# A change to a kernel

A Trainium2 kernel in raw Bass for eight cores. Each change is traced through the code before it is run; then its result is given, and at the end why.

## The inputs

From the reference program:

~~~python
kernel_name = 'mk_recurrent_d2_jaxref_1024_1cded3'
~~~

The reference program's inputs, by name, type and shape, before any split over the cores:

~~~text
L0_attn_x: float32 [8, 2048, 1024]
L0_attn_Wq: float32 [16, 64, 1024]
L0_attn_bq: float32 [16, 64]
L0_attn_Wk: float32 [16, 64, 1024]
L0_attn_bk: float32 [16, 64]
L0_attn_Wv: float32 [16, 64, 1024]
L0_attn_bv: float32 [16, 64]
L0_ffn_w_gate: float32 [2816, 1024]
L0_ffn_w_up: float32 [2816, 1024]
L0_ffn_w_down: float32 [1024, 2816]
L1_attn_norm_w: float32 [1024]
L1_attn_A_w: float32 [1024, 1024]
L1_attn_A_b: float32 [1024]
L1_attn_B_w: float32 [1024, 1024]
L1_attn_C_w: float32 [1024, 1024]
L1_attn_D_w: float32 [1024, 1024]
L1_attn_out_w: float32 [1024, 1024]
L1_attn_out_b: float32 [1024]
L1_ffn_norm_weight: float32 [1024]
L1_ffn_gate_w: float32 [8, 1024]
L1_ffn_w1: float32 [8, 2048, 1024]
L1_ffn_b1: float32 [8, 2048]
L1_ffn_w2: float32 [8, 1024, 2048]
L1_ffn_b2: float32 [8, 1024]
~~~

## The kernel

This version passes the check below. Parts that the changes do not touch are left out, as marked.

~~~python
import itertools
import numpy as np
import ml_dtypes
import concourse.bass as bass
import concourse.mybir as mybir
from concourse.bass_types import AP
from concourse.bass_utils import run_bass_kernel_spmd
F32 = mybir.dt.float32
BF16 = mybir.dt.bfloat16
I32 = mybir.dt.int32
I16 = mybir.dt.int16
AF = mybir.ActivationFunctionType
ALU = mybir.AluOpType
AX = mybir.AxisListType
B, S, D = 8, 2048, 1024
NT = S // 128
ND = D // 128
# ... lines 18 to 23 left out
KB = 1024
# ... lines 25 to 54 left out
def run_block(nc, sems, narrative):
    with nc.Block() as block:
        @block.sync
        def _(e):
            narrative(Prog("sync", e, sems))
        @block.gpsimd
        def _(e):
            narrative(Prog("gpsimd", e, sems))
        @block.tensor
        def _(e):
            narrative(Prog("tensor", e, sems))
        @block.vector
        def _(e):
            narrative(Prog("vector", e, sems))
        @block.scalar
        def _(e):
# ... lines 71 to 73 left out
SEM_NAMES = ["sx0", "sx1", "sw0", "sw1", "sw2", "sw3", "gw0", "gw1", "gw2",
             "gw3", "gpd", "sac", "sb2", "ted", "ved", "sed", "std0", "std1",
             "stx0", "stx1", "pod", "scs", "zfs", "lxc", "bvs", "xls", "sls",
             "wdl", "tls", "zls", "zst", "tst", "tris", "obrs"]
SEM_GROUPS = {"rings": 8, "wfs": 4, "ows": 2, "xts": 8, "xrs": 3, "b2s": 2, "oss": 2, "gas": 4,
              "fin": 4, "wqs": 10, "lxs": 5, "lxg": 4, "wls": 3, "wss": 2, "sos": 2, "wgs": 6,
              "x1l": 2, "x1w": 2}
SEM_NAMES += [f"{g}{i}" for g, n in SEM_GROUPS.items() for i in range(n)]
class _NSWrap:
# ... lines 83 to 85 left out
    def alloc_sbuf_tensor(self, name, shape, dtype, **kw):
        return self._nc.alloc_sbuf_tensor(self._pfx + name, shape, dtype, **kw)
# ... lines 88 to 100 left out
def done_by(inst, ctr, n=1):
    inst.then_inc(ctr.h, n)
    return (ctr, ctr.bump(n))
def after(eng, *tokens):
    for t in tokens:
        if t is not None:
            eng.wait_ge(t[0].h, t[1])
def make_consts(nc):
# ... lines 109 to 142 left out
    for n in ("rstd", "c0", "a1", "c1", "a2", "c2", "rq", "m1", "m2", "mx", "wt1", "wt2"):
# ... lines 144 to 150 left out
    const("ps2", [128, NT], I32)
    const("cnt", [128, 1], F32)
    const("cry", [128, 4], F32)
    const("flag", [128, 1], I32)
    return cs, cur[0]
CAP = 640
# ... lines 157 to 163 stand in the diff
    x_h = dram["x1"]
    w_h = dram["wabcd_t"]
    o_h = dram["out"]
    xs_h = dram["xs"]
    os_h = dram["os"]
    w1_h = dram["w1T"]
# ... lines 170 to 174 left out
    mv, bst, rstd, c0, a1, c1, a2, c2, rq = (cs[n] for n in (
        "mv", "bs1", "rstd", "c0", "a1", "c1", "a2", "c2", "rq"))
    nn, sq, rr, lg, pw, mneg = (cs[n] for n in ("nn", "sq", "rr", "lg", "pw", "mneg"))
    m1, m2, mx, wt1, wt2, ps1, ps2, cnt, flag = (cs[n] for n in (
        "m1", "m2", "mx", "wt1", "wt2", "ps1", "ps2", "cnt", "flag"))
    W8 = NT * NE
    def place(name, shape, dtype, off):
        return nc.alloc_sbuf_tensor_at(pfx + name, shape, dtype, offset=off)
    zTa = big
    hTa = big + 32 * KB
    ra = big + 64 * KB
    qa = big + 128 * KB
    assert qa + 64 * KB <= SBUF_END, qa + 64 * KB
    zT = place("zT", [128, NT * D], BF16, zTa)
    hT = place("hT", [128, ND * S], BF16, hTa)
    tall = place("tall", [128, NT * D], BF16, big + 132 * KB)
    ta, oh1, oh2, rk = (place(n, [128, W8], F32, qa + 64 * KB + 512 * i)
                        for i, n in enumerate(("ta", "oh1", "oh2", "rk")))
    msk = place("msk", [128, W8], BF16, qa + 66 * KB)
    obr = place("obr", [1, D], BF16, qa + 62 * KB)
    ring = [place(f"ring{i}", [128, 4096], BF16, ra + 8 * KB * (3, 4, 5, 6, 7, 0, 1, 2)[i])
            for i in range(8)]
    hTe = place("hTe", [128, 16 * CAP], BF16, qa)
    b2b = [place(f"b2b{i}", [128, D], F32, qa + (20 + 4 * i) * KB) for i in range(2)]
    ost = [place(f"ost{i}", [128, D], F32, qa + (28 + 4 * i) * KB) for i in range(2)]
    xTe = [place(f"xTe{i}", [128, ND * CAP], BF16, qa + (46 - 10 * i) * KB)
           for i in range(2)]
    xrow = [place(f"xrow{i}", [128, D], BF16, qa + (56 + 2 * i) * KB) for i in range(3)]
    def gate_set(tag, goff, woff, foff):
        gs = {}
        for k, n in enumerate("abcd"):
            gs[n] = [place(f"g{n}{tag}{i}", [128, 512], F32,
                           goff + (4 * k + 2 * i) * KB) for i in range(2)]
        gs["wb"] = [place(f"wb{tag}{i}", [128, 4 * D], BF16, o) for i, o in enumerate(woff)]
        gs["wf"] = [place(f"wf{tag}{i}", [128, D], F32, o) for i, o in enumerate(foff)]
        return gs
# ... lines 211 to 220 stand in the diff
    xt2 = [place(f"xt2{i}", [128, D], F32, zTa + i * 4 * KB) for i in range(4)]
    ot = [place(f"ot{i}", [128, D], F32, zTa + (16 + i * 4) * KB) for i in range(4)]
    owT = [place(f"owT{i}", [128, ND * D // 2], BF16, qa + (36 + 18 * i) * KB)
           for i in range(2)]
    def b3(t, n, w):
        b = t[:]
        return AP(b.tensor, b.offset, [list(b.ap[0]), [1, n], [0, w]])
    def r3(t):
        return t[:].rearrange("p (t e) -> p t e", e=NE)
    def rc3(k):
        b = rcs[:]
        return AP(b.tensor, b.offset + k * NE, [list(b.ap[0]), [0, NT], [1, NE]])
# ... lines 233 to 235 left out
    def start(p, bank, fb_free, bufs, k_nw2, k_id, k_pw):
        V, A, T, G, Y = p.ve, p.se, p.te, p.gp, p.sy
# ... lines 238 to 241 left out
        k_tri = done_by(G.dma_start(out=tri[:], in_=dram["tri"].ap()), p.tris, 16)
# ... lines 243 to 245 left out
        k_gw = done_by(V.tensor_tensor(
            gws[:].rearrange("p (j e) -> p j e", e=NE),
            gwf[:].rearrange("p (j e) -> p j e", e=NE), b3(nw2a, ND, NE),
            ALU.mult), p.ved)
# ... lines 250 to 256 left out
        def norm(t, x_, k_x1, k_x1f):
# ... lines 258 to 265 left out
            V.tensor_scalar(mneg[:, 0:1], mean, -1.0, None, ALU.mult)
            V.tensor_scalar(rr[:, 0:1], var, 1e-5, None, ALU.add)
# ... lines 268 to 270 left out
            V.tensor_tensor(sq[:, 1:2], var, sq[:, 0:1], ALU.mult)
            V.drain()
            V.tensor_scalar(rr[:, 1:2], sq[:, 1:2], 1e-5, None, ALU.add)
            V.tensor_scalar(rr[:, 2:3], sq[:, 1:2], 1e-6, None, ALU.add)
            k = done_by(V.tensor_scalar(rr[:, 3:4], sq[:, 1:2], 1e-5, None, ALU.add), p.ved)
            after(G, k, k_pw)
            k = done_by(G.tensor_tensor(nn[:], rr[:], pw[:], ALU.pow), p.pod)
            yield
            after(A, k)
            def scaled(out, in_, by):
                return A.activation(out, in_, AF.Identity, scale=by)
            A.activation(rstd[:, col], nn[:, 0:1], AF.Identity, scale=1.0)
# ... lines 283 to 285 left out
            k = done_by(scaled(c0[:, col], mneg[:, 0:1], nn[:, 0:1]), p.sed)
            after(A, k)
            scaled(c1[:, col], c0[:, col], nn[:, 1:2])
            k = done_by(scaled(c2[:, col], c0[:, col], nn[:, 2:3]), p.sed)
            after(A, k, k_ztr.get(t - 1))
            k_z = done_by(A.activation(zb[:], x_[:], AF.Identity, bias=c1[:, col],
                                       scale=a1[:, col]), p.sed)
            after(A, k_t.get(t - 1))
            k_x1f[t] = done_by(A.activation(xr[:], x_[:], AF.Identity, bias=c2[:, col],
                                            scale=a2[:, col]), p.sed)
            after(G, k_x1f[t], k_tst.get(t - 1), k_nw2 if t == 0 else None)
            k_t[t] = done_by(G.tensor_tensor(tb[:], xr[:], nw2b[:], ALU.mult), p.pod)
# ... lines 298 to 300 left out
            yield
# ... lines 302 to 313 left out
            yield
# ... lines 315 to 322 left out
            fb_free[b] = k_lg[t] = done_by(V.tensor_scalar(
                lg[:, t * NE:(t + 1) * NE], pq[b][:, 0:NE], rq[:, col], None, ALU.mult),
                p.ved)
            yield
        ab_tok = {}
# ... lines 328 to 331 left out
        def load_abcd(nk, w, gs, *room):
            i = wf_n.get(id(gs), 0)
            wf_n[id(gs)] = i + 1
            sl = i % len(gs["wf"])
            after(Y, wf_free.get((id(gs), sl)), *room)
            k_wf[nk, w] = sl, done_by(Y.dma_start(out=gs["wf"][sl][:], in_=w_h.ap()[nk, w]),
                                      p.wfs[sl], 16)
        def cast_abcd(nk, w, gs, *room):
            wb = gs["wb"][nk % len(gs["wb"])]
            sl, k = k_wf[nk, w]
            after(V, k, ab_free.get(nk - len(gs["wb"])), *room)
            wf_free[id(gs), sl] = ab_tok[nk, w] = done_by(V.tensor_tensor(
                wb[:, w * D:(w + 1) * D].rearrange("p (j n) -> p j n", j=ND),
                gs["wf"][sl][:].rearrange("p (j n) -> p j n", j=ND), b3(nwa, ND, 128),
                ALU.mult), p.ved)
        k_bank = {}
# ... lines 348 to 353 stand in the diff
            after(Y, k_zst[4 * c + 3], k_zst[4 * c + 2], *room)
# ... lines 355 to 366 stand in the diff
                    inst = T.matmul(bank[:], wb[:, w * D + j * 128: w * D + (j + 1) * 128],
                                    strided_ap(zT, ch * 4 * D + j * 128,
# ... lines 369 to 386 stand in the diff
                    else:
                        inst = A.activation(g_[:], bank[:], AF.Sigmoid)
# ... lines 389 to 395 stand in the diff
                    V.drain()
                    if nk < K0:
                        V.tensor_copy(cry[:, nk:nk + 1], carry[nk])
# ... lines 399 to 408 stand in the diff
        def load_piece():
            k = piece_next[0]
            if k >= 8 * NE:
                return
            piece_next[0] += 1
            e, i = k // 8, k % 8
            if k >= 8:
                after(G, piece_free[k - 8])
# ... lines 417 to 425 left out
                    [:, 4 * q:4 * q + 4, :]
            piece_tok[k] = done_by(G.dma_start(out=d_, in_=s_), sem, 16)
        l1 = L1()
        l1.norm = norm
        l1.k_bank = k_bank
        l1.load_z = load_z
# ... lines 432 to 439 stand in the diff
            after(Y, k_dn, k_lg[last], k_t[last], k_zst[last], k_zst[last - 1],
                  k_xst[last], k_xst[last - 1])
            for c in range(4):
                after(Y, k_tst[4 * c + 3])
                k_tl[c] = done_by(Y.dma_start(
                    out=tall[:, c * 4 * D:(c + 1) * 4 * D].rearrange("p (t d) -> p t d", t=4),
                    in_=dram["trow"].ap()[c * 512:(c + 1) * 512, :]
                    .rearrange("(t p) d -> p t d", p=128)), p.xts[4 + c], 16)
            after(G, k_dn)
            k_cast = done_by(G.dma_start(out=obr[:], in_=dram["outb_row"].ap()), p.obrs, 16)
            def top(src, one, best):
# ... lines 451 to 454 left out
                V.tensor_tensor(r3(rk), r3(rk), rc3(0), ALU.mult)
# ... lines 456 to 460 left out
            after(V, k_lg[last])
            top(lg, oh1, m1)
            V.scalar_tensor_tensor(ta[:], oh1[:], -1e30, lg[:], ALU.mult, ALU.add)
            V.drain()
            top(ta, oh2, m2)
            k_m = done_by(V.tensor_tensor(msk[:], oh1[:], oh2[:], ALU.add), p.ved)
# ... lines 467 to 475 stand in the diff
                                start=False, stop=(s == NT - 1))
            done_by(inst, p.ted)
            ctp = pq[6]
            for tc in range(NT):
                inst = T.matmul(ctp[:, 0:NE], ones[:], msk[:, tc * NE:(tc + 1) * NE],
                                start=(tc == 0), stop=(tc == NT - 1))
            k_rk = done_by(inst, p.ted)
            after(V, k_rk)
            V.tensor_scalar(ta[:], rkp[:, 0:W8], float(CAP), 1e6, ALU.is_ge, ALU.mult)
            V.tensor_tensor(r3(rk), rkp[:, 0:W8].rearrange("p (t e) -> p t e", e=NE),
                            rc3(1), ALU.add)
            V.tensor_reduce(cnt[:], ctp[:, 0:NE], axis=AX.X, op=ALU.max)
            V.drain()
            V.tensor_tensor(rk[:], rk[:], ta[:], ALU.add)
            V.tensor_scalar(flag[:], cnt[:], float(CAP), None, ALU.is_gt)
            V.drain()
            V.tensor_tensor(oh1[:], oh1[:], rk[:], ALU.mult)
            V.tensor_tensor(oh2[:], oh2[:], rk[:], ALU.mult)
            V.drain()
            V.tensor_reduce(m1[:], r3(oh1), axis=AX.X, op=ALU.add)
            V.tensor_reduce(m2[:], r3(oh2), axis=AX.X, op=ALU.add)
            V.drain()
            V.tensor_copy(ps1[:], m1[:])
            k_pos = done_by(V.tensor_copy(ps2[:], m2[:]), p.ved)
            last_slot = G.to_reg(SLOTS - 1)
            after(G, k_pos, k_fill)
            for tc in range(NT):
                after(G, k_tl[tc // 4])
                for ps in (ps1, ps2):
                    k_sc = done_by(G.indirect_dma_start(
# ... lines 506 to 513 stand in the diff
            V.tensor_scalar(wt1[:], wt2[:], 1.0, None, ALU.add)
            V.drain()
# ... lines 516 to 522 stand in the diff
            n_row = [0]
            blocks = [(e, blk) for e in range(NE) for blk in range(NBLK)]
            k_row = {}
            def load_rows():
                k = n_row[0]
                if k == len(blocks):
# ... lines 529 to 549 stand in the diff
            k_b2 = {}
            b2_free = {}
            def load_b2(e):
                after(Y, b2_free.get(e - 2), k_sc if e < 2 else None)
                k_b2[e] = done_by(Y.dma_start(
                    out=b2b[e % 2][:],
                    in_=b2_h.ap()[:, e * D:(e + 1) * D].partition_broadcast(128)),
# ... lines 557 to 566 stand in the diff
            k_mm2 = {}
            k_o = {}
            ost_n = [0]
            for e in range(NE):
                load_b2(e)
                if e == NE - 1:
                    k_room = xrow_free[(NE * NBLK - 1) % 3]
                    for w in (3, 1, 0, 2):
                        load_abcd(K0, w, g2nd, k_room)
                    for w in (3, 1, 0, 2):
                        cast_abcd(K0, w, g2nd, k_room)
                after(T, k_xT[e])
                for hc in range(16):
# ... lines 580 to 582 left out
                    after(T, k_bank.get(b), k_bank.get(b + 1))
# ... lines 584 to 591 left out
                    k_mm = done_by(inst, p.ted)
                    if hc % 4 == 3:
                        piece_free[e * 8 + hc // 4] = k_mm
                        load_piece()
                    after(A, k_mm, k_sc if e == 0 and hc == 0 else None)
                    k_bank[b] = k_bank[b + 1] = k_h[e] = done_by(A.activation(
                        hTe[:, hc * CAP:(hc + 1) * CAP].rearrange("p (n c) -> p n c", n=2),
                        two_banks(b), AF.Gelu, bias=b1s[:, e * 16 + hc: e * 16 + hc + 1]),
# ... lines 600 to 603 left out
                for blk in range(NBLK):
                    o_ = ost[ost_n[0] % 2]
                    k_o_free = k_o.get(ost_n[0] - 2)
                    for half in range(2):
                        b = 4 + (blk % 2) * 2 + half
                        after(T, k_mm2.get(b))
                        for hc in range(16):
                            inst = T.matmul(
                                pq[b][:],
                                hTe[:, hc * CAP + blk * 128: hc * CAP + (blk + 1) * 128],
                                ring[4 + hc // 4][:, (hc % 4) * D + half * 512:
                                                  (hc % 4) * D + (half + 1) * 512],
                                start=(hc == 0), stop=(hc == 15))
                        k_mm = done_by(inst, p.ted)
                        after(V, k_mm, k_b2[e])
                        if half == 0:
                            after(V, k_o_free, k_sc if e == 0 and blk == 0 else None)
                        k_mm2[b] = done_by(V.tensor_tensor(
                            o_[:, half * 512:(half + 1) * 512], pq[b][:],
                            b2b[e % 2][:, half * 512:(half + 1) * 512], ALU.add), p.ved)
                    s0 = e * CAP + blk * 128
                    after(Y, k_mm2[b])
# ... lines 626 to 628 left out
                    if e + 1 < NE:
                        turn_rows(e + 1, blk)
                        load_rows()
                b2_free[e] = k_mm2[b]
                for q in range(4):
                    piece_free[e * 8 + 4 + q] = k_mm
                for q in range(4):
                    load_piece()
# ... lines 637 to 687 stand in the diff
                k_ow[i] = done_by(G.dma_start(
# ... lines 689 to 700 stand in the diff
                if nk == ND - 2:
                    load_ow(0, ab_free[nk])
                    load_ow(1, ab_tok[ND - 1, 2])
            k_ab = ab_free[ND - 1]
            k_ps = {}
# ... lines 706 to 712 stand in the diff
                    k_x2[tc] = done_by(Y.dma_start(
                        out=xt2[tc % 4][:], in_=x_h.ap()[tc * 128:(tc + 1) * 128, :]),
                        p.xts[tc % 4], 16)
            for tc in range(3):
                load_x(tc)
# ... lines 718 to 730 stand in the diff
                        inst = T.matmul(pq[b][:], hT[:, j * S + tc * 128: j * S + (tc + 1) * 128],
                                        owT[j // 4][:, (j % 4) * D + half * 512: (j % 4) * D + (half + 1) * 512],
                                        start=False, stop=(j == ND - 1))
                    k_y = done_by(inst, p.ted)
                    after(V, k_y, k_n)
                    o_ = ot[r][:, half * 512:(half + 1) * 512]
                    k_ps[b] = done_by(V.tensor_tensor(o_, pq[b][:], o_, ALU.add), p.ved)
                V.drain()
                after(V, k_gy[tc])
                k_m = done_by(V.tensor_tensor(ot[r][:], ot[r][:], gy[:, tc * D:(tc + 1) * D],
                                              ALU.mult), p.ved)
                after(G, k_m, k_x2[tc])
                k_x2f[tc] = done_by(G.tensor_tensor(ot[r][:], ot[r][:], xt2[r][:], ALU.add),
                                    p.pod)
                after(Y, k_x2f[tc])
                k_st[tc] = done_by(Y.dma_start(out=o_h.ap()[tc * 128:(tc + 1) * 128, :],
                                               in_=ot[r][:]), p.fin[r], 16)
            after(Y, *(k_st[NT - 4 + i] for i in range(4)))
            return flag
        l1.rest = rest
# ... lines 751 to 753 left out
def make_l0(nc, dram, pq, psum, cs, big, make_l1_, pfx="a_"):
    x_h = dram["x"]
# ... lines 756 to 759 left out
    def place(name, shape, dtype, off):
        return nc.alloc_sbuf_tensor_at(pfx + name, shape, dtype, offset=off)
# ... lines 762 to 765 left out
    w_at = big
# ... lines 767 to 808 left out
    def narrative(p):
        V, A, T, G, Y = p.ve, p.se, p.te, p.gp, p.sy
        for t, h in ((ident, "ident"), (negm, "negm")):
            k_id = done_by(G.dma_start(out=t[:], in_=dram[h].ap()), p.gpd, 16)
# ... lines 813 to 817 left out
        for i, (n, g, col, w) in enumerate(pieces):
            k_w[n, g] = done_by(G.dma_start(
# ... lines 820 to 822 left out
            if (n, g) == ("v", 0):
                k_bv = done_by(G.dma_start(
# ... lines 825 to 830 left out
        def load_x(i):
# ... lines 832 to 834 left out
            k_ld[i] = done_by(Y.dma_start(out=(xf + [xt2])[n][:],
                                          in_=x_h.ap()[i * 128:(i + 1) * 128, :]), p.lxs[n], 16)
# ... lines 837 to 847 left out
        def bn(i):
# ... lines 849 to 856 left out
            k = done_by(V.tensor_scalar(ve0[:, i:i + 1], mv0[:, 2 * i + 1:2 * i + 2], 1e-5,
                                        None, ALU.add), p.ved)
            after(G, k, k_pw)
            k = done_by(G.tensor_tensor(rs0[:, i:i + 1], ve0[:, i:i + 1], pw[:, 0:1],
                                        ALU.pow), p.pod)
            yield
            after(V, k)
            k_st[i] = done_by(V.scalar_tensor_tensor(
                nm0[:, i:i + 1], mv0[:, 2 * i:2 * i + 1], -1.0, rs0[:, i:i + 1],
                ALU.mult, ALU.mult), p.ved)
# ... lines 867 to 882 left out
        def norm_tile(i):
            buf = (xf + [xt2])[x_buf(i)]
            after(A, k_ld[i], k_st[i], k_tr.get(i - 2))
            k_xf[i] = done_by(A.activation(xnb[i % 2][:], buf[:], AF.Identity,
                                           bias=nm0[:, i:i + 1], scale=rs0[:, i:i + 1]),
                              p.sed)
        def turn_tile(i):
# ... lines 890 to 892 left out
            assert c < 2 or all(tag in done for tag, _ in chunk_tasks(c - 2))
            after(T, k_xf[i], k_id if i == 0 else None)
            for j in range(ND):
                inst = T.transpose(bk[:, j * 128:(j + 1) * 128],
                                   xnb[i % 2][:, j * 128:(j + 1) * 128], ident[:])
                if j == 3:
                    yield
# ... lines 900 to 904 left out
            yield
        def qk_group(which, c, hp):
# ... lines 907 to 910 left out
            for j in range(ND):
# ... lines 912 to 915 left out
                if j % 2 == 1 and j < ND - 1:
                    yield
# ... lines 918 to 920 left out
            if which == "q":
                after(A, qk_last.get(c - 2))
                fb_free[b] = k_q[c, hp] = done_by(A.activation(
                    dst[:, hp * 512:(hp + 1) * 512], pq[b], AF.Identity,
                    bias=bqs[:, hp:hp + 1], scale=0.125), p.sed)
            else:
                fb_free[b] = k_k[c, hp] = done_by(A.activation(
                    dst[:, hp * S + c * 512: hp * S + (c + 1) * 512], pq[b], AF.Identity,
                    bias=bks[:, hp:hp + 1], scale=1.0), p.sed)
            yield
# ... lines 931 to 980 left out
        k_row = {}
# ... lines 982 to 1028 left out
        def x_norm(t):
            after(A, k_ld[t])
            k_xf[t] = done_by(A.activation(qb[2][:, 0:D], qb[2][:, 0:D], AF.Identity,
                                           bias=nm0[:, t:t + 1], scale=rs0[:, t:t + 1]), p.sed)
# ... lines 1033 to 1042 left out
        def load_unit(u):
            if u < len(units):
                src, w, _ = units[u]
# ... lines 1046 to 1049 left out
        def turn_unit(u, k):
            _, w, dst = units[u]
# ... lines 1052 to 1071 left out
        def quant_units():
            load_unit(0)
            load_unit(1)
            k_m = {}
# ... lines 1076 to 1123 left out
        gs = [bn(i) for i in range(4)]
# ... lines 1125 to 1315 left out
        l1 = new_l1(p, bank, fb_free, dict(zb=zb, zTt=zTt, tb=tb, xr=xr, nw2b=nw2b), k_nw2, k_id, k_pw)
# ... lines 1317 to 1320 left out
        k_hT = {}
        k_dn = {}
# ... lines 1323 to 1328 left out
        k_gs = {}
        k_xst = {}
        k_sbf = {}
        def x_turn(t):
# ... lines 1333 to 1340 left out
            fb_free[b] = k_xqT[t] = done_by(A.activation(xqT[t % 2][:], bk, AF.Identity,
                                                         scale=1.0), p.sed)
        def gate_up(t, s):
# ... lines 1344 to 1348 left out
            for half in range(2):
                after(T, k_h.get((half, s % 2)))
                for j in range(ND):
                    inst = T.matmul(pq[b + half][:, 0:w], xqT[t % 2][:, j * 128:(j + 1) * 128],
                                    strided_ap(wg, (2 * i0 + half) * D + j * 128,
# ... lines 1354 to 1356 left out
                if half == 0:
# ... lines 1358 to 1364 left out
            k_h[1, s % 2] = k_g[hf] = done_by(V.tensor_tensor(d_, pq[b + 1][:, 0:w], d_,
                                                              ALU.mult), p.ved)
        def h_turn(t, hf):
# ... lines 1368 to 1370 left out
            for c0, n in ((11 * hf, 8), (11 * hf + 8, 3)):
                b = bank()
                bk = pq[b].bitcast(BF16)
                for c in range(n):
                    o0 = (c0 + c - 11 * hf) * 128
# ... lines 1376 to 1378 left out
                after(A, k, k_dn.get(t - 1))
                fb_free[b] = k_hT[t] = done_by(A.activation(
                    hqT[:, c0 * 128:(c0 + n) * 128], bk[:, 0:n * 128], AF.Identity, scale=1.0),
                    p.sed)
        def tail_loads(t):
# ... lines 1384 to 1388 left out
            after(Y, k_x1f.get(t - 2), k_xst.get(t - 2))
            k_x1l[t] = done_by(Y.dma_start(out=x1t[t % 2][:],
                                           in_=x_h.ap()[t * 128:(t + 1) * 128, :]),
                               p.x1l[t % 2], 16)
        def down(t, half):
            after(T, k_hT[t], k_wd if t == 0 else None, k_gs.get(t - 1))
            for c in range(NI):
                inst = T.matmul(pq[4 + half], hqT[:, c * 128:(c + 1) * 128],
                                strided_ap(wd, half * 4 * FFN_I + c * 128,
                                           [[FFN_I, 4], [1, 128]]),
                                start=(c == 0), stop=(c == NI - 1))
            k_dn[t] = done_by(inst, p.ted)
        def gate_silu(t):
            after(A, k_dn[t], k_sg.get(t - 1))
            k_gs[t] = done_by(A.activation(gb[:], psum[:, 2048:3072], AF.Silu), p.sed)
        def residual(t):
            after(V, k_gs[t], k_sl[t])
            k_sbf[t] = k = done_by(V.tensor_tensor(gb[:], gb[:], sb[:], ALU.mult), p.ved)
            after(G, k, k_x1l[t])
            k_sg[t] = k_x1[t] = done_by(G.tensor_tensor(x1t[t % 2][:], x1t[t % 2][:], gb[:],
                                                        ALU.add), p.pod)
        def x1_store(t):
            after(Y, k_x1[t])
            k_xst[t] = done_by(Y.dma_start(out=x1_h.ap()[t * 128:(t + 1) * 128, :],
                                           in_=x1t[t % 2][:]), p.x1w[t % 2], 16)
        k_zero = done_by(G.memset(zt[:], 0.0), p.pod)
# ... lines 1415 to 1428 left out
        k_fill = None
        for t in range(NT):
            prev, more, done_, last_ = t > 0, t + 1 < NT, t > 1, t == NT - 1
            nrm = l1.norm(t - 2, x1t[t % 2], k_x1, k_x1f) if done_ else iter(())
            if done_:
                gate_silu(t - 2)
# ... lines 1435 to 1468 left out
            k_fill = zero_piece(t - 2) or k_fill
            next(nrm, None)
# ... lines 1471 to 1477 left out
            next(nrm, None)
# ... lines 1479 to 1487 left out
            next(nrm, None)
# ... lines 1489 to 1491 left out
            next(nrm, None)
            k_c[1] = quant_c(k, 1, HW)
        l1.k_bank.update({0: k_h[0, 0], 1: k_h[1, 0], 2: k_h[0, 1], 3: k_h[1, 1]})
        t = NT - 1
        gate_silu(t - 1)
# ... lines 1497 to 1505 left out
        l1.group(0, 0)
        nrm = l1.norm(t - 1, x1t[(t - 1) % 2], k_x1, k_x1f)
        next(nrm)
# ... lines 1509 to 1514 left out
        next(nrm)
        next(nrm)
        down(t, 1)
        next(nrm)
        gate_silu(t)
        residual(t)
        after(G, k_dn[t])
        for i in range(3):
            l1.load_piece()
        x1_store(t)
        l1.cast_w(1, 0)
        l1.cast_w(1, 2)
        l1.load_w(2, 3)
        l1.load_w(2, 1)
# ... lines 1529 to 1545 stand in the diff
    p.ve.bn_stats(stt[:, 6:12], xtile[:, 512:1024])
    p.ve.drain()
    p.ve.bn_aggr(stt[:, 12:14], stt[:, 0:12])
    p.ve.drain()
    p.ve.tensor_scalar(stt[:, 14:15], stt[:, 13:14], eps, None, ALU.add) \
        .then_inc(p.ved.h, 1)
# ... lines 1552 to 1558 left out
    p.ve.scalar_tensor_tensor(stt[:, 12:13], stt[:, 12:13], -1.0,
                              stt[:, 15:16], ALU.mult, ALU.mult) \
# ... lines 1561 to 1563 left out
    inst = p.se.activation(xn_out, xtile, AF.Identity,
                           bias=stt[:, 12:13], scale=stt[:, 15:16])
    if out2 is not None:
        inst = p.se.activation(out2, xtile, AF.Identity,
                               bias=stt[:, 12:13], scale=stt[:, 15:16])
    return inst
def make_l1_attn(nc, dram, pq, pfx="c_"):
    x_h = dram["x1"]
# ... lines 1572 to 1587 left out
    owT = nc.alloc_sbuf_tensor("owT", [128, ND * D], BF16)
# ... lines 1589 to 1592 left out
    obr = nc.alloc_sbuf_tensor("obr", [1, D], BF16)
# ... lines 1594 to 1603 left out
    def narrative(p):
# ... lines 1605 to 1612 left out
        for j in range(ND):
            p.gp.dma_start(out=owT[:, j * D:(j + 1) * D],
# ... lines 1615 to 1623 left out
        for (dst, row) in ((nwb, nwr), (obb, obr)):
            for vh in range(2):
# ... lines 1626 to 1633 left out
                p.se.activation(dst[:, vh * 512:(vh + 1) * 512], bank[:],
                                AF.Identity, scale=1.0).then_inc(p.sed.h, 1)
                se_bc.append(p.sed.bump())
# ... lines 1637 to 1644 left out
        for i in range(NT):
# ... lines 1646 to 1649 left out
            p.sy.dma_start(out=xt[sl][:], in_=x_h.ap()[i * 128:(i + 1) * 128, :]) \
# ... lines 1651 to 1657 left out
            se_xn.append(p.sed.bump())
# ... lines 1659 to 1667 left out
            p.ve.tensor_scalar(stt[:, 1:2], stt[:, 0:1], 1.0 / D, 1e-5,
                               ALU.mult, ALU.add).then_inc(p.ved.h, 1)
# ... lines 1670 to 1680 left out
            p.ve.tensor_tensor(tmp[:], xn1t[sl][:], nwb[:], ALU.mult) \
# ... lines 1682 to 1684 left out
            p.se.activation(xn2b[sl][:], tmp[:], AF.Identity,
                            scale=stt[:, 2:3]).then_inc(p.sed.h, 1)
# ... lines 1687 to 1689 left out
            ve_x2.append(p.ved.v)
# ... lines 1691 to 1699 left out
            te_tr.append(p.ted.bump())
# ... lines 1701 to 1704 left out
            ve_evac.append(p.ved.bump())
# ... lines 1706 to 1712 left out
        for nk in range(ND):
# ... lines 1714 to 1726 left out
            for w in range(4):
                for ch in range(4):
                    bank = pq[(w * 4 + ch) % 2]
                    if not (nk == 0 and w == 0 and ch < 2):
                        p.te.wait_ge(p.sed.h, se_ev[(w * 4 + ch - 2) % 100]
                                     if False else se_gprev2)
                    for j in range(ND):
                        inst = p.te.matmul(
                            bank[:],
                            wsl[sl][:, (w * ND + j) * 128:(w * ND + j + 1) * 128],
                            xn2T[:, j * S + ch * 512: j * S + (ch + 1) * 512],
# ... lines 1738 to 1741 left out
                    if w == 0:
                        p.se.wait_ge(p.ved.h, ve_dbprev) if ve_dbprev else None
                        p.se.activation(ga[:, ch * 512:(ch + 1) * 512], bank[:],
                                        AF.Sigmoid, bias=ab_sb[:, nk:nk + 1]) \
                            .then_inc(p.sed.h, 1)
                    elif w == 1:
                        p.se.activation(gb_[:, ch * 512:(ch + 1) * 512], bank[:],
                                        AF.Identity, scale=1.0).then_inc(p.sed.h, 1)
                    elif w == 2:
                        p.se.activation(gc[:, ch * 512:(ch + 1) * 512], bank[:],
                                        AF.Sigmoid).then_inc(p.sed.h, 1)
                    else:
                        p.se.activation(gd[:, ch * 512:(ch + 1) * 512], bank[:],
                                        AF.Sigmoid).then_inc(p.sed.h, 1)
# ... lines 1756 to 1765 left out
            p.ve.tensor_tensor(hT[:, nk * S:(nk + 1) * S], gc[:], hs_[:],
                               ALU.mult).then_inc(p.ved.h, 1)
# ... lines 1768 to 1771 left out
        for tc in range(NT):
            sl = tc % 2
            b0 = pq[2 + (tc % 2) * 2]
# ... lines 1775 to 1821 left out
def make_l1_ffn(nc, dram, pq, pfx="d_"):
    x_h = dram["x1"]
# ... lines 1824 to 1860 left out
    def narrative(p):
# ... lines 1862 to 1880 left out
        for vh in range(2):
# ... lines 1882 to 1887 left out
            p.se.activation(nwb[:, vh * 512:(vh + 1) * 512], bank[:],
                            AF.Identity, scale=1.0).then_inc(p.sed.h, 1)
# ... lines 1890 to 1895 left out
        for i in range(NT):
# ... lines 1897 to 1912 left out
            p.ve.tensor_scalar(stt[:, 1:2], stt[:, 0:1], 1.0 / D, 1e-6,
                               ALU.mult, ALU.add).then_inc(p.ved.h, 1)
# ... lines 1915 to 1929 left out
            p.se.activation(tb[sl][:], tmp[:], AF.Identity,
                            scale=stt[:, 2:3]).then_inc(p.sed.h, 1)
# ... lines 1932 to 1951 left out
        for tc in range(NT):
# ... lines 1953 to 1964 left out
            p.se.activation(gl[:, tc * NE:(tc + 1) * NE], bank[:, 0:NE],
                            AF.Identity, scale=1.0).then_inc(p.sed.h, 1)
# ... lines 1967 to 1969 left out
        for tc in range(NT):
# ... lines 1971 to 1996 left out
            p.ve.tensor_scalar(c8, c8, gsc[:, 12:13], None, ALU.mult) \
# ... lines 1998 to 2006 left out
        for e in range(NE):
# ... lines 2008 to 2014 left out
            for q in range(4):
# ... lines 2016 to 2025 left out
                w1qv.append((sq, sq.bump(16)))
# ... lines 2027 to 2035 left out
            for vh in range(2):
# ... lines 2037 to 2041 left out
                p.se.activation(b2b[:, vh * 512:(vh + 1) * 512], bank[:],
                                AF.Identity, scale=1.0).then_inc(p.sed.h, 1)
                se_b2prev = p.sed.bump()
            for hf in range(4):
# ... lines 2046 to 2048 left out
                for hc in range(NHC2):
# ... lines 2050 to 2067 left out
                    p.se.activation(
                        hTh[:, hc * 512:(hc + 1) * 512],
                        bank[:], AF.Gelu, bias=b1s[:, e * 16 + hc: e * 16 + hc + 1]) \
# ... lines 2071 to 2076 left out
                for tr in range(4):
                    tc = hf * 4 + tr
                    for dh in range(2):
# ... lines 2080 to 2100 left out
                        p.ve.scalar_tensor_tensor(a_sl, bank[:], ce, a_sl,
                                                  ALU.mult, ALU.add)
                        p.ve.drain()
                        p.ve.scalar_tensor_tensor(
                            a_sl, b2b[:, dh * 512:(dh + 1) * 512], ce, a_sl,
                            ALU.mult, ALU.add).then_inc(p.ved.h, 1)
# ... lines 2107 to 2116 left out
        for tc in range(NT):
# ... lines 2118 to 2123 left out
            p.sy.dma_start(out=xt[sl][:], in_=x_h.ap()[tc * 128:(tc + 1) * 128, :]) \
# ... lines 2125 to 2144 left out
            p.ve.tensor_tensor(otb[sl][:], s1b[sl][:], tdst, ALU.mult)
            p.ve.drain()
            p.ve.tensor_tensor(otb[sl][:], xt[sl][:], otb[sl][:], ALU.add) \
# ... lines 2148 to 2173 left out
def build_fused():
# ... lines 2175 to 2186 left out
    base = nc.sbuf_base
    narrC = make_l1_attn(nc, dram, pq)
    nc.sbuf_base = base
    narrD = make_l1_ffn(nc, dram, pq)
    nc.sbuf_base = base
    cs, big = make_consts(nc)
# ... lines 2193 to 2200 stand in the diff
            phase_barrier(p)
            narrD(p)
    run_block(nc, sems, narrative)
    return nc
def _prep_inputs(inputs):
    x = np.ascontiguousarray(np.asarray(inputs["L0_attn_x"], dtype=np.float32))
# ... lines 2207 to 2278 left out
~~~

## The check

Each version is built for the chip and then run in the instruction-level simulator with its race detector on. The run must end, and the outputs must be finite and agree with the reference within bounds. A version can fail by a data race, a semaphore race, a deadlock, NaN or inf, wrong values, a read of memory that it has not written, or a refusal by the build. The simulator fills memory that was never written with NaN and refuses most reads of bytes that still belong to an earlier tile.

## Change 1, to the kernel above

~~~diff
--- before.py
+++ after.py
@@ -157,7 +157,7 @@
 NBLK = CAP // 128
 SLOTS = NE * CAP
 HALF = CAP // 2
-K0 = 3
+K0 = 4
 class L1:
     pass
 def make_l1(nc, dram, pq, cs, big, spare, pfx="e_"):
@@ -211,10 +211,12 @@
     cry = cs["cry"]
     fin = qa + 68352
     assert fin + 8 * KB <= SBUF_END
-    g1st = gate_set("p", hTa + 12 * KB, [big + (60 + 8 * i) * KB for i in range(K0)],
+    g1st = gate_set("p", hTa + 12 * KB, [big + (60 + 8 * i) * KB for i in range(3)],
                     (spare, hTa + 8 * KB, big + 84 * KB))
     g2nd = gate_set("q", qa, (qa + 36 * KB, qa + 46 * KB),
                     (qa + 54 * KB, qa + 58 * KB, fin, fin + 4 * KB))
+    ga3 = [place(f"ga3{i}", [128, 512], F32, fin + 2 * i * KB) for i in range(2)]
+    sg = place("sg", [128, D], F32, qa + 32 * KB)
     gy = place("gy", [128, NT * D], F32, ra)
     gb0 = [place(f"gb0{i}", [128, D], F32, qa + (16 + 8 * i) * KB) for i in range(2)]
     gb1 = [place(f"gb1{i}", [128, D], F32, qa + (20 + 8 * i) * KB) for i in range(2)]
@@ -348,6 +350,7 @@
         k_g = {n: {} for n in "abcd"}
         n_ch = [0]
         k_hT = {}
+        k_hs = {}
         k_zl = {}
         carry = {}
         def load_z(c, *room):
@@ -355,12 +358,13 @@
             k_zl[c] = done_by(Y.dma_start(out=zT[:, c * 4 * D:(c + 1) * 4 * D],
                                           in_=dram["z_img"].ap()[:, c * 4 * D:(c + 1) * 4 * D]),
                               p.xts[c], 16)
-        def group(nk, ch, gs):
+        def group(nk, ch, gs, *room):
             wb = gs["wb"][nk % len(gs["wb"])]
             r = n_ch[0] % 2
             n_ch[0] += 1
+            b0 = 4 * r if nk >= K0 else 0
             for n, w in (("d", 3), ("b", 1), ("a", 0), ("c", 2)):
-                b = "dbac".index(n)
+                b = b0 + "dbac".index(n)
                 bank = pq[b]
                 after(T, k_bank.get(b), ab_tok[nk, w], k_zl[ch])
                 for j in range(ND):
@@ -369,18 +373,19 @@
                                                [[D, 4], [1, 128]]),
                                     start=(j == 0), stop=(j == ND - 1))
                 k_mm = done_by(inst, p.ted)
-                g_ = gs[n][r]
+                g_ = ga3[r] if (n, nk) == ("a", 3) else gs[n][r]
                 if n == "b":
                     after(V, k_mm, k_g["d"][r])
                     k_bank[b] = k_g["b"][r] = done_by(V.tensor_tensor(
                         g_[:], bank[:], gs["d"][r][:], ALU.mult), p.ved)
                     V.drain()
+                    yield
                     continue
                 if n == "d":
                     after(A, k_mm, k_g["b"].get(r))
                     inst = A.activation(g_[:], bank[:], AF.Sigmoid)
                 else:
-                    after(A, k_mm, k_hT.get(r))
+                    after(A, k_mm, k_hT.get(r), *room)
                     if n == "a":
                         inst = A.activation(g_[:], bank[:], AF.Sigmoid,
                                             bias=abs_[:, nk:nk + 1])
@@ -389,7 +394,7 @@
                 k_bank[b] = k_g[n][r] = done_by(inst, p.sed)
                 if n == "a":
                     after(V, k_g["a"][r])
-                    V.tensor_tensor_scan(gs["b"][r][:], gs["a"][r][:], gs["b"][r][:],
+                    V.tensor_tensor_scan(gs["b"][r][:], g_[:], gs["b"][r][:],
                                          zcol[:] if ch == 0 else carry[nk],
                                          ALU.mult, ALU.add)
                     carry[nk] = gs["b"][r][:, 511:512]
@@ -399,10 +404,14 @@
                         carry[nk] = cry[:, nk:nk + 1]
                 elif n == "c":
                     after(V, k_g["c"][r])
-                    k_hT[r] = done_by(V.tensor_tensor(
+                    k_hT[r] = k_hs[nk, ch] = done_by(V.tensor_tensor(
                         hT[:, nk * S + ch * 512: nk * S + (ch + 1) * 512],
                         gs["c"][r][:], gs["b"][r][:], ALU.mult), p.ved)
+                yield
             ab_free[nk] = k_mm
+        def whole(*a):
+            for _ in group(*a):
+                pass
         piece_tok = {}
         piece_free = {}
         piece_next = [0]
@@ -432,8 +441,9 @@
         l1.load_piece = load_piece
         l1.load_w = lambda nk, w, *room: load_abcd(nk, w, g1st, *room)
         l1.cast_w = lambda nk, w, *room: cast_abcd(nk, w, g1st, *room)
-        l1.group = lambda nk, ch: group(nk, ch, g1st)
-        def rest(k_dn, k_xst, k_fill):
+        l1.group = lambda nk, ch: whole(nk, ch, g1st)
+        l1.parts = lambda nk, ch: group(nk, ch, g1st)
+        def rest(k_dn, k_gs, k_xst, k_fill):
             last = NT - 1
             load_z(3)
             k_tl = {}
@@ -467,9 +477,11 @@
             k_wt = done_by(V.tensor_tensor(wt2[:], m2[:], m1[:], ALU.subtract), p.ved)
             for w in (0, 2):
                 cast_abcd(2, w, g1st)
-            group(1, 0, g1st)
+            for w in (3, 1, 0, 2):
+                load_abcd(3, w, g1st)
+            whole(1, 1, g1st)
             rkp = pq[7]
-            after(T, k_m, k_tri)
+            after(T, k_m, k_tri, k_gs)
             T.matmul(rkp[:, 0:W8], tri[:], msk[:], start=True, stop=False)
             for s in range(1, NT):
                 inst = T.matmul(rkp[:, s * NE:W8], ones[:], msk[:, 0:W8 - s * NE],
@@ -506,8 +518,14 @@
                         out=xs_h.ap(), out_offset=bass.IndirectOffsetOnAxis(ps[:, tc:tc + 1], 0),
                         in_=tall[:, tc * D:(tc + 1) * D], in_offset=None,
                         bounds_check=last_slot, oob_is_err=False), p.scs, 16)
-            for nk, ch in ((1, 1), (1, 2), (0, 3), (1, 3), (2, 0), (2, 1), (2, 2), (2, 3)):
-                group(nk, ch, g1st)
+            for nk, ch in ((1, 2), (0, 3), (1, 3)):
+                whole(nk, ch, g1st)
+            for w in (3, 1):
+                cast_abcd(3, w, g1st)
+            whole(2, 0, g1st)
+            for w in (0, 2):
+                cast_abcd(3, w, g1st)
+            whole(2, 1, g1st)
             after(A, k_wt)
             k_ex = done_by(A.activation(wt2[:], wt2[:], AF.Exp), p.sed)
             after(V, k_ex)
@@ -516,7 +534,6 @@
             V.reciprocal(wt1[:], wt1[:])
             V.drain()
             V.tensor_tensor(wt2[:], wt2[:], wt1[:], ALU.mult)
-            k_first = k_hT[(n_ch[0] - 1) % 2]
             xrow_free = {}
             k_xT = {}
             bank_tr = {}
@@ -529,21 +546,21 @@
                     return
                 n_row[0] += 1
                 e, blk = blocks[k]
-                after(Y, xrow_free.get(k % 3), k_sc if k < 3 else None)
+                after(Y, xrow_free.get(k % 3), *((k_sc, ab_tok[3, 2]) if k < 3 else ()))
                 s0 = e * CAP + blk * 128
                 k_row[k] = done_by(Y.dma_start(
                     out=xrow[k % 3][:], in_=xs_h.ap()[s0:s0 + 128, :]), p.xrs[k % 3], 16)
             def turn_rows(e, blk):
                 k = e * NBLK + blk
                 row = xrow[k % 3]
-                b = blk % 4
+                b = blk % 4 + (4 if e == 0 else 0)
                 bank = pq[b][:].bitcast(BF16)
-                after(T, k_row[k], k_bank.get(b))
+                after(T, k_row[k], k_bank.get(b), k_pos if k == 0 else None)
                 for j in range(ND):
                     inst = T.transpose(bank[:, j * 128:(j + 1) * 128],
                                        row[:, j * 128:(j + 1) * 128], ident[:])
                 k_tt = xrow_free[k % 3] = done_by(inst, p.ted)
-                after(A, k_tt, k_first if k == 0 else None)
+                after(A, k_tt, ab_tok[3, 2] if k == 0 else None)
                 k_bank[b] = k_xT[e] = done_by(A.activation(
                     strided_ap(xTe[e % 2], blk * 128, [[CAP, ND], [1, 128]]),
                     bank.rearrange("p (j c) -> p j c", j=ND), AF.Identity, scale=1.0), p.sed)
@@ -557,10 +574,26 @@
                     p.b2s[e % 2], 16)
             for blk in range(3):
                 load_rows()
-            for blk in range(NBLK):
-                turn_rows(0, blk)
-                load_rows()
-            after(G, k_first)
+            for nk, ch in ((2, 2), (2, 3), (3, 0), (3, 1)):
+                whole(nk, ch, g1st, k_dn, k_fill)
+            whole(3, 2, g1st)
+            turn_rows(0, 0)
+            load_rows()
+            turn_rows(0, 1)
+            load_rows()
+            last_g = group(3, 3, g1st)
+            next(last_g)
+            next(last_g)
+            turn_rows(0, 2)
+            load_rows()
+            next(last_g)
+            turn_rows(0, 3)
+            load_rows()
+            for _ in last_g:
+                pass
+            turn_rows(0, 4)
+            load_rows()
+            after(G, k_hs[3, 3])
             for i in range(3):
                 load_piece()
             k_h = {}
@@ -637,51 +670,63 @@
             k_moe = k_mm
             k_oall = [k_o[ost_n[0] - 2], k_o[ost_n[0] - 1]]
             k_gy = {}
-            gb_free = {}
             k_xg = {}
+            k_xn = {}
+            k_in = {}
+            k_mix = {}
+            def load_gate_x(tc):
+                if tc < NT:
+                    after(Y, k_moe if tc == 0 else None)
+                    k_xg[tc] = done_by(Y.dma_start(
+                        out=gy[:, tc * D:(tc + 1) * D],
+                        in_=x_h.ap()[tc * 128:(tc + 1) * 128, :]), p.xts[tc % 8], 16)
             def gather_pair(tc):
+                if tc >= NT:
+                    return
                 r = tc % 2
-                after(Y, k_moe if tc == 0 else None)
-                k_xg[tc] = done_by(Y.dma_start(
-                    out=gy[:, tc * D:(tc + 1) * D], in_=x_h.ap()[tc * 128:(tc + 1) * 128, :]),
-                    p.xts[tc % 8], 16)
                 after(G, *(k_oall if tc == 0 else ()))
-                after(G, gb_free.get(tc - 2))
-                ks = []
+                after(G, k_mix.get(tc - 2))
+                k_in[tc] = []
                 for n, (ps, buf) in enumerate(((ps1, gb0), (ps2, gb1))):
-                    ks.append(done_by(G.indirect_dma_start(
+                    k_in[tc].append(done_by(G.indirect_dma_start(
                         out=buf[r][:], out_offset=None, in_=os_h.ap(),
                         in_offset=bass.IndirectOffsetOnAxis(ps[:, tc:tc + 1], 0),
                         bounds_check=last_slot, oob_is_err=False), p.gas[2 * r + n], 16))
-                return ks
-            def gate_tile(tc, ks):
+            def gate_norm(tc):
+                g_ = gy[:, tc * D:(tc + 1) * D]
+                after(A, k_xg[tc])
+                k_xn[tc] = done_by(A.activation(g_, g_, AF.Identity, bias=c0[:, tc:tc + 1],
+                                                scale=rstd[:, tc:tc + 1]), p.sed)
+            def gate_mix(tc):
                 r = tc % 2
                 g_ = gy[:, tc * D:(tc + 1) * D]
-                after(A, k_xg[tc])
-                k = done_by(A.activation(g_, g_, AF.Identity, bias=c0[:, tc:tc + 1],
-                                         scale=rstd[:, tc:tc + 1]), p.sed)
-                after(V, k, *ks)
+                after(V, k_xn[tc], *k_in[tc])
                 V.scalar_tensor_tensor(g_, gb0[r][:], wt1[:, tc:tc + 1], g_,
                                        ALU.mult, ALU.add)
                 V.drain()
-                k = done_by(V.scalar_tensor_tensor(g_, gb1[r][:], wt2[:, tc:tc + 1], g_,
-                                                   ALU.mult, ALU.add), p.ved)
-                after(A, k)
-                k = done_by(A.activation(gb1[r][:], g_, AF.Sigmoid), p.sed)
+                k_mix[tc] = done_by(V.scalar_tensor_tensor(
+                    g_, gb1[r][:], wt2[:, tc:tc + 1], g_, ALU.mult, ALU.add), p.ved)
+            def gate_silu(tc):
+                g_ = gy[:, tc * D:(tc + 1) * D]
+                after(A, k_mix[tc], k_gy.get(tc - 1))
+                k = done_by(A.activation(sg[:], g_, AF.Sigmoid), p.sed)
                 after(G, k)
-                k_gy[tc] = gb_free[tc] = done_by(G.tensor_tensor(g_, g_, gb1[r][:], ALU.mult),
-                                                 p.pod)
-            k_pair = {}
+                k_gy[tc] = done_by(G.tensor_tensor(g_, g_, sg[:], ALU.mult), p.pod)
             for tc in range(2):
-                k_pair[tc] = gather_pair(tc)
+                load_gate_x(tc)
+                gather_pair(tc)
             seen = [0]
             def gate_step():
+                tc = seen[0]
                 seen[0] += 1
-                tc = seen[0] - 3
-                if 0 <= tc < NT:
-                    gate_tile(tc, k_pair[tc])
-                    if tc + 2 < NT:
-                        k_pair[tc + 2] = gather_pair(tc + 2)
+                load_gate_x(tc + 2)
+                if 0 <= tc - 3 < NT:
+                    gate_silu(tc - 3)
+                if 0 <= tc - 2 < NT:
+                    gate_mix(tc - 2)
+                    gather_pair(tc)
+                if tc < NT:
+                    gate_norm(tc)
             k_ow = {}
             def load_ow(i, k):
                 after(G, k)
@@ -689,12 +734,13 @@
                     out=owT[i][:].rearrange("p (j n) -> p j n", j=4),
                     in_=dram["outwT"].ap()[i * 512:(i + 1) * 512, :]
                     .rearrange("(j p) n -> p j n", p=128)), p.ows[i], 16)
+            k_bank.update(k_mm2)
             for nk in range(K0, ND):
                 order_ = (3, 1, 0, 2) if nk + 1 < ND else ()
                 for w in order_:
                     load_abcd(nk + 1, w, g2nd)
                 for ch in range(4):
-                    group(nk, ch, g2nd)
+                    whole(nk, ch, g2nd)
                     if order_:
                         cast_abcd(nk + 1, order_[ch], g2nd)
                     gate_step()
@@ -706,7 +752,7 @@
             k_x2 = {}
             k_x2f = {}
             k_st = {}
-            after(T, k_ow[0], k_ow[1], k_hT[0], k_hT[1], k_cast)
+            after(T, k_ow[0], k_ow[1], k_cast)
             def load_x(tc):
                 if tc < NT:
                     after(Y, k_ab if tc == 0 else None, k_x2f.get(tc - 4))
@@ -718,13 +764,17 @@
             for tc in range(NT):
                 r = tc % 4
                 load_x(tc + 3)
+                if tc < 3:
+                    gate_step()
+                if tc % 4 == 0:
+                    after(T, k_hs[ND - 1, tc // 4])
                 after(A, k_x2[tc], k_st.get(tc - 4), k_ab if tc == 0 else None)
                 k_n = done_by(A.activation(ot[r][:], xt2[r][:], AF.Identity,
                                            bias=c0[:, tc:tc + 1], scale=rstd[:, tc:tc + 1]),
                               p.sed)
                 for half in range(2):
-                    b = 4 + (tc % 2) * 2 + half
-                    after(T, k_ps.get(b), k_mm2.get(b))
+                    b = (tc % 2) * 2 + half
+                    after(T, k_ps.get(b), k_bank.get(b))
                     T.matmul(pq[b][:], ones[0:1, :], obr[:, half * 512:(half + 1) * 512],
                              start=True, stop=False)
                     for j in range(ND):
@@ -1529,17 +1579,23 @@
         l1.group(0, 1)
         nrm = l1.norm(t, x1t[t % 2], k_x1, k_x1f)
         next(nrm)
+        l1.group(0, 2)
+        next(nrm)
         l1.cast_w(2, 3)
         l1.cast_w(2, 1)
         l1.load_w(2, 0)
         l1.load_w(2, 2)
-        l1.group(0, 2)
+        g = l1.parts(1, 0)
+        next(g)
+        next(g)
         next(nrm)
-        next(nrm)
+        next(g)
+        next(g)
+        next(g, None)
         next(nrm)
         for i in range(2):
             l1.load_piece()
-        return l1, k_dn[NT - 1], k_xst, k_fill
+        return l1, k_dn[NT - 1], k_gs[NT - 1], k_xst, k_fill
     return narrative
 def _emit_layernorm(p, xn_out, xtile, stt, eps=1e-5, out2=None):
     p.ve.bn_stats(stt[:, 0:6], xtile[:, 0:512])
@@ -2193,8 +2249,8 @@
     layer0 = make_l0(nc, dram, pq, psum, cs, big,
                      lambda spare: make_l1(nc, dram, pq, cs, big, spare))
     def narrative(p):
-        l1, k_dn, k_xst, k_fill = layer0(p)
-        over = l1.rest(k_dn, k_xst, k_fill)
+        l1, k_dn, k_gs, k_xst, k_fill = layer0(p)
+        over = l1.rest(k_dn, k_gs, k_xst, k_fill)
         with p.eng.If(p.eng.value_load(over[0:1, 0:1])):
             phase_barrier(p)
             narrC(p)
~~~

### Trace

1. Hunks, in the diff's order.
- `K0` 3 → 4. It sets the first/second set boundary and the number `K0` in `load_abcd`, `cast_abcd` and `group`.
- `g1st` keeps three `wb`. New `ga3` (2 KiB each at `fin`) and `sg` (4 KiB at `qa+32K`).
- `group` becomes a generator with `room`, alternates banks 0-3 and 4-7 for nk ≥ K0, uses `ga3` for the nk=3 `a` gate, and records `k_hs`.
- `rest`: weight 3 is loaded and cast through `g1st`. Groups are reordered, and the nk=3 groups run before the experts.
- `turn_rows(0, …)` uses banks 4-7. Row loads and xTe writes wait `ab_tok[3,2]`.
- Gate tile pipeline is split into norm, mix and silu, with `gy`, `gb0`, `gb1` and `sg`.
- `k_bank.update(k_mm2)`. The final product uses banks 0-3 and waits `k_hs[7, c]`.
- Layer 0 end: group (1,0) is issued in parts, and `k_gs` is returned.

2. Map of the shared bytes, in KiB from `big`. hT nk is 32+4nk to 36+4nk. The g1st gates are a 44-48, b 48-52, c 52-56, d 56-60. `wb` is 60-68, 68-76, 76-84, and `wf` is spare, 40-44, 84-88. From `qa` (= 128): hTe 0-20, b2b 20-28, ost 28-36, xTe1 36-46, xTe0 46-56, xrow 56-62, obr 62-64. g2nd gates are 0-16, `wb[0]` 36-44, `wb[1]` 46-54, and `wf` is 54-58, 58-62, fin, fin+4.

3. hT nk=3 covers 44-48, the first set's `ga`. Is `ga` live then? For nk=3, `g_ = ga3[r] if (n, nk) == ("a", 3)` moves the gate out. The last `ga` read is the scan of (2,3) on V, and the `V.drain()` after it comes before the nk=3 `hT` write in V's queue. The ACT writes of `ga` precede that scan through `after(V, k_g["a"][r])`. Closed. `ga3` occupies fin to fin+4K, inside the asserted `fin + 8 * KB <= SBUF_END`.

4. Weight 3 through g1st. Twelve loads come first, so i = 12..15 gives slots 0,1,2,0 for w 3,1,0,2. Slot 1 (40-44) is hT nk=2. Could the hT write precede its reader? `for w in (3, 1): cast_abcd(3, w, g1st)` stands before `whole(2, 0, g1st)`, so V reads it first, and that group's `V.drain()` comes between this read and the `hT` write. The cast target is `wb[3 % 3]` = `wb[0]`, guarded by `ab_free.get(0)`, set by the already issued (0,3). Closed. The carry index 3 fits `cry` [128, 4].

5. Pieces 5, 6, 7 land in rings at 64-88, over g1st's `wb` and wf slot 2. `after(G, k_hs[3, 3])` is V's c product, which waited for the last matmul. TensorE matmuls complete in program order by the Trainium skill's TensorE page, so every reader of `wb` is done. Closed.

6. Banks 4-7 in `turn_rows(0, …)`. Banks 6 and 7 held the counts. For k = 0 T waits `k_pos`, a V token that follows the reads of `rkp` and `ctp`. Block 4 reuses bank 4 behind `k_bank.get(4)`. The experts' second product into bank 4 follows `after(T, k_xT[0])`, the last ACT evacuation. Closed. (3,3) in parts uses banks 0-3 only, so it does not collide with these.

7. The second set's preload. At e = NE-1:
`for w in (3, 1, 0, 2): cast_abcd(K0, w, g2nd, k_room)`.
The target is `wb = gs["wb"][nk % len(gs["wb"])]`. With nk = 3 this was index 1, qa+46..54, inside xTe0. With nk = 4 it is index 0, qa+36..44, inside xTe1 (36-46).
Which xTe is live at e = NE-1? The definition of `NE` is left out, but `W8 = NT * NE` suggests 8, and the old placement over xTe0 makes sense only with NE-1 odd. The live buffer is then `xTe[7 % 2]` = xTe1, at qa+36K.

8. Is that cast ordered after expert 7's reads of xTe1? V waits are `k` (the wf DMA), `ab_free.get(nk - 2)` and `k_room`. `ab_free[2]` is an old first-set matmul. `k_room = xrow_free[(NE * NBLK - 1) % 3]` is the PE transpose of row block (7,4), issued during expert 6. None covers a matmul of expert 7.
The casts are also issued before expert 7's first product in the narrative, where T does `after(T, k_xT[e])` and waits for ACT bank tokens. Its wait `k_mm2.get(b)` for the second product names, for blocks 0 and 1, expert 6's additions, which precede the casts on V. So no first-product matmul of expert 7 is ordered against the V write in either direction.

9. The bytes. xTe1 holds [128, 8*640] bf16, and j block 0 is its first 1280 bytes. Cast w=3 writes offsets 6-8 KiB of the buffer, w=1 2-4, w=0 0-2, w=2 4-6. Together they cover 8 of its 10 KiB, which hold the j = 0..5 blocks and part of j = 6. The body of the first-product matmul is left out, but its input per `k_xT[e]` is xTe[e % 2], and all ND blocks are contracted.
Besides T, ACT's evacuation of row block (7,4) writes xTe1 with stride `[CAP, ND]`. `k_room` is the transpose `k_tt`, not the evacuation `k_xT[7]`, so V's write is unordered with that ACT write too. Two unordered pairs exist on the same SBUF bytes.

10. Could NE be odd? Then the old version's index-1 target, xTe0, would have been the live buffer and would have had the same conflict, yet that version passed. This confirms that NE-1 is odd and that the new index hits the live buffer.

11. Remaining places. `sg` at qa+32..36 covers ost1. Silu follows `k_mix`, hence the gathers, which waited for `k_oall`. Closed. Gate steps: 16 in the loop plus 3 in the final one, so silu reaches tile 15 at step 18. The silu of tile 0 falls at step 3, before its use. `gather_pair(tc)` waits `k_mix[tc-2]`, which is the last reader of gb0 and gb1. Closed. The final banks 0-3 wait `k_bank.get(b)`, the last evacuations of groups on r = 0. Closed. `load_gate_x` waits for `k_moe` once on the in-order Y queue before it overwrites the rings. Closed.

12. Ranking. Nothing earlier than the last expert was found unordered. The fault in steps 7-9 exists on every schedule: V casts weight 4 into xTe1 with no wait tying it to expert 7's matmuls or to the ACT evacuation. The values would be corrupted as well, but the race detector is on and meets the unordered accesses before any output comparison. The forecast is a data race in SBUF at qa+36K.

Verdict before the run: it fails with a data race (chance of passing: 4 in 100).

### Result

The version failed with a data race.

~~~text
RaceCondition: Single-core race (core 0)
WRITE(e_wfp0_180) without proper synchronization with prior op WRITE(e_wfp0_180) that updates wfs0 to 80, but this WRITE only waited on wfs0 >= 64. Both are SDMA packets (numbered per (queue, engine) ring, over the whole run, in the order their producers registered them): prior is packets on HWDGE queue of SP (qSPDynamicHW) engines 0,1,2,3,4,5,6,7,8,9,10,11,12,13,14,15 (#351 on engine 0); current is packets on HWDGE queue of SP (qSPDynamicHW) engines 0,1,2,3,4,5,6,7,8,9,10,11,12,13,14,15 (#354 on engine 0): same ring (engine 0), but no packet from #351 up to (not including) #354 carries DMB or [cut]
Prior Instruction I-937 :  SP DMACopy out=[dt.float32@e_wfp0_180_set:[[1024, 128], [1, 1024]]] in=[dt.float32@wabcd_t_set+1966080:[[1024, 128], [1, 1024]]] queue=qSPDynamicHW mode=Copy oob_is_err=True cce_op=AluOpType.bypass single_packet=False ant_dge_precooked=True  update:S[wfs0]+=16
Current Instruction I-943 :  SP DMACopy out=[dt.float32@e_wfp0_180_set:[[1024, 128], [1, 1024]]] in=[dt.float32@wabcd_t_set+1835008:[[1024, 128], [1, 1024]]] queue=qSPDynamicHW mode=Copy oob_is_err=True cce_op=AluOpType.bypass single_packet=False ant_dge_precooked=True  update:S[wfs0]+=16
~~~

## Trying a fix

The message, cut at its end, sets I-943 against I-937: both write `wfp0`. Offsets 1966080 and 1835008, over 131072, give 15 and 14: loads (3, 3) and (3, 2). Twelve earlier loads fill three slots, so the new `for w in (3, 1, 0, 2)` loop takes 0, 1, 2, 0. `wf_free` is read at emission, before cast (3, 3), so (3, 2) waits only for cast (2, 1), hence 64. Step 4 wrongly closed this. Load (3, 2) must follow cast (3, 3), not merely a DMA. Two hidden slips are also mended: steps 7-9's `wb[0]` over xTe1, where swapping `wb` also moves `owT[0]` off the live `wb[1]`; and `load_gate_x(15)`, which reuses `xts7` while no SP wait covers load 7.

~~~diff
--- before.py
+++ after.py
@@ -214,5 +214,5 @@
     g1st = gate_set("p", hTa + 12 * KB, [big + (60 + 8 * i) * KB for i in range(3)],
                     (spare, hTa + 8 * KB, big + 84 * KB))
-    g2nd = gate_set("q", qa, (qa + 36 * KB, qa + 46 * KB),
+    g2nd = gate_set("q", qa, (qa + 46 * KB, qa + 36 * KB),
                     (qa + 54 * KB, qa + 58 * KB, fin, fin + 4 * KB))
     ga3 = [place(f"ga3{i}", [128, 512], F32, fin + 2 * i * KB) for i in range(2)]
@@ -223,5 +223,5 @@
     xt2 = [place(f"xt2{i}", [128, D], F32, zTa + i * 4 * KB) for i in range(4)]
     ot = [place(f"ot{i}", [128, D], F32, zTa + (16 + i * 4) * KB) for i in range(4)]
-    owT = [place(f"owT{i}", [128, ND * D // 2], BF16, qa + (36 + 18 * i) * KB)
+    owT = [place(f"owT{i}", [128, ND * D // 2], BF16, qa + (46 + 8 * i) * KB)
            for i in range(2)]
     def b3(t, n, w):
@@ -478,5 +478,5 @@
             for w in (0, 2):
                 cast_abcd(2, w, g1st)
-            for w in (3, 1, 0, 2):
+            for w in (3, 1, 0):
                 load_abcd(3, w, g1st)
             whole(1, 1, g1st)
@@ -523,4 +523,5 @@
             for w in (3, 1):
                 cast_abcd(3, w, g1st)
+            load_abcd(3, 2, g1st)
             whole(2, 0, g1st)
             for w in (0, 2):
@@ -677,5 +678,5 @@
             def load_gate_x(tc):
                 if tc < NT:
-                    after(Y, k_moe if tc == 0 else None)
+                    after(Y, k_moe if tc == 0 else None, k_xn.get(tc - 8))
                     k_xg[tc] = done_by(Y.dma_start(
                         out=gy[:, tc * D:(tc + 1) * D],
~~~

Load (3, 2) now waits for cast (3, 3), and cast (3, 2) still precedes every row load. Weight 4 goes over xTe0, whose readers end before `k_room`; weight 5 reaches xTe1 only after group (4, 0). `owT` takes 46-54 and 54-62, below `obr`. The new SP waits name casts or norms emitted earlier, so no cycle appears. The remaining risk is an overlap or a bank hazard in left-out lines; a pass is likelier than not. Chance of passing: 77 in 100.

The patched version passed the check.

The run confirms that the patched version passes; it was not run on a chip. The patch cures the reported fault: load (3, 2) now waits for cast (3, 3), which gives up its prefetch across groups (1, 1) to (1, 3). No run tested the `wb`/`owT` move or the `k_xn` wait alone. The xTe1 slip assumes an odd `NE - 1`, and `NE` is left out. The `k_xn` wait also covers tiles 8 to 14, already ordered.

## Why change 1 failed

The deciding rule comes from the message and the Trainium skill's DMA page: a DMA's write is not ordered after an earlier DMA's write, even on the same queue, without a wait that covers the earlier one's completion. Before the change, weight 3 went through `g2nd`, whose four staging slots took its four loads, so no slot was loaded twice before its cast. A chip would be harmed too: w=3's staging tile can be replaced before its cast (not run).

The trace in hindsight. The outcome was right, but the message reports another cause: steps 7 to 9 decided it with the cast into xTe1, which the message does not name.

Step 4 computed "slots 0,1,2,0" but of the staging slots it asked only about slot 1, under `hT`, before it said "Closed". That closing is false for slot 0, which takes both the first and the fourth load.

Step 12's "Nothing earlier than the last expert was found unordered" is true only of what the trace looked for: the reported pair of loads comes before the experts. Its forecast "a data race in SBUF at qa+36K" is false, since the pair writes staging slot 0.

Step 7 rested on the parity of `NE`, which is left out and which step 10 only infers from the earlier version's pass. The failing run does not settle the xTe1 conflict, because it stopped earlier; the patched version puts `wb[0]` at qa+46K and so lacks it.

Step 11 closed `load_gate_x` by the rings alone and did not ask about the reuse of `p.xts[tc % 8]` by tiles tc and tc - 8. The patched version adds the wait `k_xn.get(tc - 8)`, but no run shows that the detector would have objected without it.

To carry over. When a change prefetches through a rotating staging buffer, count the loads issued before the first cast against the number of slots, and check which use of the slot each load's free token belongs to, as it stands when the code that emits that load runs.
